# A change to a kernel

A Trainium2 kernel in Tile for eight cores. Each change is traced through the code before it is run; then its result is given, and at the end why.

## The inputs

From the reference program:

~~~python
kernel_name = 'mk_adj_resnorm_d2_adj_r2_97401a'
~~~

The reference program's inputs, by name, type and shape, before any split over the cores:

~~~text
x: bfloat16 [8, 1024, 384]
adj: bfloat16 [8, 1024, 1024]
L0_gnn_Wq: bfloat16 [384, 384]
L0_gnn_Wk: bfloat16 [384, 384]
L0_gnn_Wv: bfloat16 [384, 384]
L0_gnn_bv: bfloat16 [384]
L0_gnn_Wo: bfloat16 [384, 384]
L0_gnn_bo: bfloat16 [384]
L1_gnn_Wq: bfloat16 [384, 384]
L1_gnn_Wk: bfloat16 [384, 384]
L1_gnn_Wv: bfloat16 [384, 384]
L1_gnn_bv: bfloat16 [384]
L1_gnn_Wo: bfloat16 [384, 384]
L1_gnn_bo: bfloat16 [384]
~~~

## The kernel

This version passes the check below.

~~~python
import concourse.bass as bass
from concourse import mybir
from concourse.masks import make_identity
AF = mybir.ActivationFunctionType
OP = mybir.AluOpType
BF = mybir.dt.bfloat16
F32 = mybir.dt.float32
NTOK, D, H = 1024, 384, 12
SCALE = D ** -0.5
EPS = 1e-5
PE_BIAS = (0,)
POOL_MUL = (7,)
RANKS = ("core_a", "core_b", "hbm")
def input_shard_spec():
    return {"x": (RANKS, None, None), "adj": (RANKS, None, None)}
def kernel(tc, ins, outs):
    nc = tc.nc
    out = outs[0]
    from contextlib import ExitStack
    with ExitStack() as es:
        cp = es.enter_context(tc.tile_pool(name="const", bufs=1))
        pp = es.enter_context(tc.tile_pool(name="pring", bufs=10))
        ep = es.enter_context(tc.tile_pool(name="every", bufs=2))
        wp = es.enter_context(tc.tile_pool(name="work", bufs=2))
        ps_s = es.enter_context(tc.tile_pool(name="ps_s", bufs=3, space=bass.MemoryType.PSUM))
        ps_o = es.enter_context(tc.tile_pool(name="ps_o", bufs=1, space=bass.MemoryType.PSUM))
        xT0 = cp.tile([128, 3, NTOK], BF, name="xT0")
        xT1 = xT0
        xn0 = cp.tile([128, 8, D], BF, name="xn0")
        xn1 = cp.tile([128, 8, D], BF, name="xn1")
        adjT = cp.tile([128, 8, NTOK], BF, name="adjT")
        W = {}
        x = ins["x"]
        adj = ins["adj"]
        for l in range(2):
            for n in ("Wq", "Wk", "Wv", "Wo"):
                W[n, l] = cp.tile([128, 3, D], BF, name=f"{n}{l}")
        def loadw(n, l, lo=0, hi=D):
            nc.sync.dma_start_transpose(out=W[n, l][:, :, lo:hi], in_=ins[f"L{l}_gnn_{n}"][lo:hi, :])
        def loadx(c):
            nc.sync.dma_start_transpose(out=xT0[:, :, c * 512:(c + 1) * 512], in_=x[0, c * 512:(c + 1) * 512, :])
        def loada(c, k0, k1):
            nc.sync.dma_start_transpose(out=adjT[:, k0:k1, c * 512:(c + 1) * 512],
                                        in_=adj[0, c * 512:(c + 1) * 512, k0 * 128:k1 * 128])
        loadw("Wq", 0, 0, 128)
        loadw("Wk", 0, 0, 128)
        loadx(0)
        loada(0, 0, 4)
        loadw("Wv", 0)
        loadx(1)
        loada(0, 4, 8)
        loadw("Wq", 0, 128, 384)
        loadw("Wk", 0, 128, 384)
        loada(1, 0, 8)
        loadw("Wo", 0)
        for n in ("Wq", "Wk", "Wv", "Wo"):
            loadw(n, 1)
        nc.sync.dma_start(out=xn0[:], in_=x[0].rearrange("(a p) d -> p a d", p=128))
        bvt, cpad = {}, {}
        for l in range(2):
            bvt[l] = cp.tile([128, 3], BF, name=f"bv{l}")
            nc.scalar.dma_start(out=bvt[l][:], in_=ins[f"L{l}_gnn_bv"].rearrange("(a p) -> p a", p=128))
        bo = cp.tile([1, 2, D], BF, name="bo")
        for l in range(2):
            nc.scalar.dma_start(out=bo[:, l, :], in_=ins[f"L{l}_gnn_bo"].rearrange("(a p) -> a p", a=1))
        ident = cp.tile([128, 128], BF, name="ident")
        ident2 = cp.tile([128, 128], BF, name="ident2")
        make_identity(nc, ident[:])
        nc.gpsimd.tensor_scalar(ident2[:], ident[:], 2.0, 0.0, OP.mult, OP.add)
        idb = [ident2, ident]
        ones = cp.tile([128, 128], BF, name="ones")
        nc.gpsimd.memset(ones[:], 1.0)
        sel = cp.tile([128, 128], BF, name="sel")
        nc.gpsimd.memset(sel[:], 0.0)
        nc.gpsimd.memset(sel[0:1, :], 1.0)
        half = cp.tile([128, 4], F32, name="half")
        nc.gpsimd.memset(half[:], -0.5)
        for l in range(2):
            cpad[l] = cp.tile([128, D], BF, name=f"cpad{l}")
            nc.gpsimd.memset(cpad[l][:], 0.0)
        qT = cp.tile([128, 3, NTOK], BF, name="qT")
        kT = cp.tile([128, 2, 3, NTOK], BF, name="kT")
        V = cp.tile([128, 2, 8, D], BF, name="V")
        OT = cp.tile([128, 3, NTOK], BF, name="OT")
        EK = [kt for kt in range(8) if kt not in PE_BIAS]
        E = cp.tile([128, 2, len(EK), NTOK], BF, name="E")
        mine = xn0
        def stile():
            return ps_s.tile([128, 2, 512], F32, name="S")
        def exp_bias(kt, c):
            cs = slice(c * 512, (c + 1) * 512)
            e1 = wp.tile([128, 512], F32, name="e1")
            i = EK.index(kt)
            nc.scalar.activation(e1[:], adjT[:, kt, cs], AF.Exp)
            nc.gpsimd.tensor_tensor(E[:, 0, i, cs], e1[:], e1[:], OP.mult)
            nc.gpsimd.tensor_copy(E[:, 1, i, cs], e1[:])
        def rowbias(l):
            p = stile()[:, 0, :]
            for j in range(3):
                nc.tensor.matmul(p[0:1, 0:D], bvt[l][:, j:j + 1], W["Wo", l][:, j, :], start=(j == 0), stop=(j == 2))
            nc.vector.tensor_tensor(cpad[l][0:1, :], p[0:1, 0:D], bo[0:1, l, :], OP.add)
        def qk_proj(l, xT, g, c, act=False):
            p = stile()
            for i, wn in enumerate(("Wq", "Wk")):
                for j in range(3):
                    nc.tensor.matmul(p[:, i, :], W[wn, l][:, j, g * 128:(g + 1) * 128], xT[:, j, c * 512:(c + 1) * 512],
                                     start=(j == 0), stop=(j == 2))
            nc.vector.tensor_scalar_mul(qT[:, g, c * 512:(c + 1) * 512], p[:, 0, :], SCALE)
            if act:
                nc.scalar.copy(kT[:, l, g, c * 512:(c + 1) * 512], p[:, 1, :])
            else:
                nc.vector.tensor_copy(kT[:, l, g, c * 512:(c + 1) * 512], p[:, 1, :])
        def v_proj(l, xT, t):
            p = stile()
            for i in range(2):
                for j in range(3):
                    nc.tensor.matmul(p[:, i, 0:D], xT[:, j, (t + i) * 128:(t + i + 1) * 128], W["Wv", l][:, j, :],
                                     start=(j == 0), stop=(j == 2))
            nc.vector.tensor_copy(V[:, l, t:t + 2, :], p[:, :, 0:D])
        def scores(l, c, g, kt):
            P = pp.tile([128, 4, 512], BF, name="P")
            cs = slice(c * 512, (c + 1) * 512)
            pe = kt in PE_BIAS
            Ss = []
            for hp in range(2):
                S = stile()
                Ss.append(S)
                for i in range(2):
                    r = 32 * (2 * hp + i)
                    nc.tensor.matmul(S[:, i, :], kT[r:r + 32, l, g, kt * 128:(kt + 1) * 128],
                                     qT[r:r + 32, g, cs], start=True, stop=not pe)
            for hp in range(2):
                S = Ss[hp]
                if pe:
                    for i in range(2):
                        nc.tensor.matmul(S[:, i, :], idb[l][:], adjT[:, kt, cs], start=False, stop=True)
                Ph = P[:, 2 * hp:2 * hp + 2, :]
                nc.scalar.activation(Ph, S[:], AF.Exp)
                if not pe:
                    eng = nc.gpsimd if kt in POOL_MUL else nc.vector
                    eng.tensor_tensor(Ph, Ph, E[:, l, EK.index(kt), cs].unsqueeze(1).broadcast_to([128, 2, 512]), OP.mult)
            return P
        def av(l, g, kt, P, O, Z, first, last):
            for h in range(4):
                hh = 4 * g + h
                nc.tensor.matmul(O[32 * h:32 * h + 32, :], V[:, l, kt, hh * 32:hh * 32 + 32], P[:, h, :],
                                 start=first, stop=last, skip_group_check=True)
            for h in range(4):
                nc.tensor.matmul(Z[32 * h:32 * h + 32, :], ones[:, 0:32], P[:, h, :],
                                 start=first, stop=last, skip_group_check=True)
        def normalize(c, g, O, Z):
            T1 = wp.tile([128, 512], F32, name="T1")
            R = wp.tile([128, 16], F32, name="R")
            nc.vector.transpose(T1[:], Z[:])
            nc.vector.reciprocal(R[:], T1[:].rearrange("p (b k) -> p b k", k=32)[:, :, 0])
            T2 = wp.tile([128, 512], F32, name="T2")
            nc.vector.transpose(T2[:], R[:].unsqueeze(2).broadcast_to([128, 16, 32]))
            nc.vector.tensor_tensor(OT[:, g, c * 512:(c + 1) * 512], O[:], T2[:], OP.mult)
        LAG = 2
        def attention(l, c, order):
            done = {}
            seq = [(g, kt) for g in range(3) for kt in [k for gg, k in order if gg == g]]
            pos = 0
            cur = {}
            def drain(lag):
                nonlocal pos
                while pos < 24 and seq[pos] in done and len(done) - pos > lag:
                    g, kt = seq[pos]
                    if pos % 8 == 0:
                        cur["O"] = ps_o.tile([128, 512], F32, name="O")
                        cur["Z"] = ps_o.tile([128, 512], F32, name="Z")
                    av(l, g, kt, done[g, kt], cur["O"], cur["Z"], pos % 8 == 0, pos % 8 == 7)
                    if pos % 8 == 7:
                        normalize(c, g, cur["O"], cur["Z"])
                    pos += 1
            for g, kt in order:
                done[g, kt] = scores(l, c, g, kt)
                drain(LAG)
                yield
            drain(0)
        def finish(l, c, t, dst):
            tt = 4 * c + t
            y = stile()[:, 0, 0:D]
            for g in range(3):
                nc.tensor.matmul(y, OT[:, g, tt * 128:(tt + 1) * 128], W["Wo", l][:, g, :],
                                 start=(g == 0), stop=False)
            nc.tensor.matmul(y, ident[:], (xn0 if l == 0 else xn1)[:, tt, :], start=False, stop=False)
            nc.tensor.matmul(y, sel[:], cpad[l][:], start=False, stop=True)
            st = wp.tile([128, 6], F32, name="st")
            mv = wp.tile([128, 2], F32, name="mv")
            rs = wp.tile([128, 1], F32, name="rs")
            ve = wp.tile([128, 1], F32, name="ve")
            nc.vector.bn_stats(st[:], y)
            nc.vector.bn_aggr(mv[:], st[:])
            nc.vector.tensor_scalar_add(ve[:], mv[:, 1:2], EPS)
            nc.gpsimd.tensor_tensor(rs[:], ve[:], half[:, 0:1], OP.pow)
            nc.vector.tensor_scalar(dst, y, mv[:, 0:1], rs[:], OP.subtract, OP.mult)
        def to_xT(tt):
            p = stile()[:, 0, :].bitcast(BF)
            for j in range(3):
                nc.tensor.transpose(p[:, j * 128:(j + 1) * 128], xn1[:, tt, j * 128:(j + 1) * 128], ident[:])
            nc.vector.tensor_copy(xT1[:, :, tt * 128:(tt + 1) * 128], p[:, 0:D].rearrange("p (j k) -> p j k", j=3))
        ORD0 = [(g, kt) for g in range(3) for kt in range(8)]
        ORD1 = ([(0, kt) for kt in range(4)] + [(1, kt) for kt in range(4)] + [(0, kt) for kt in range(4, 8)]
                + [(1, kt) for kt in range(4, 8)] + [(2, kt) for kt in range(8)])
        qk_proj(0, xT0, 0, 0, act=True)
        at = attention(0, 0, ORD0)
        next(at)
        v_proj(0, xT0, 0)
        v_proj(0, xT0, 2)
        qk_proj(0, xT0, 0, 1)
        for kt in range(8):
            if kt in EK:
                exp_bias(kt, 0)
        v_proj(0, xT0, 4)
        v_proj(0, xT0, 6)
        for g in (1, 2):
            for c in range(2):
                qk_proj(0, xT0, g, c)
        for kt in range(8):
            if kt in EK:
                exp_bias(kt, 1)
        rowbias(0)
        rowbias(1)
        def run(at):
            for _ in at:
                pass
        def close0(c):
            for t in range(4):
                finish(0, c, t, xn1[:, 4 * c + t, :])
                to_xT(4 * c + t)
            for g in range(3):
                qk_proj(1, xT1, g, c)
            for t in (0, 2):
                v_proj(1, xT1, 4 * c + t)
        run(at)
        close0(0)
        run(attention(0, 1, ORD0))
        close0(1)
        every = []
        for c in range(2):
            run(attention(1, c, ORD1 if c == 0 else ORD0))
            for t in range(4):
                finish(1, c, t, mine[:, 4 * c + t, :])
            for h in range(2):
                ev = ep.tile([128, 8, 2 * D], BF, name="every")
                with tc.collective(replica_groups=[list(range(8))], shared_outs=[ev[:]], sems=1) as cc:
                    (recv,) = cc.sems
                    cc.remote_dma_broadcast_einops(ev[:], mine[:, 4 * c + 2 * h:4 * c + 2 * h + 2, :].rearrange("p t d -> p (t d)"),
                                                   remote_sem=recv, repeat="R p f -> S p R f")
                    cc.wait_inc(recv, 16, acquire=[ev[:]])
                r0 = c * 512 + h * 256
                for r in range(8):
                    eng = nc.sync if r % 2 == 0 else nc.scalar
                    eng.dma_start(out=out[r, r0:r0 + 256, :].rearrange("(t p) d -> p t d", p=128),
                                  in_=ev[:, r, :].rearrange("p (t d) -> p t d", t=2))
~~~

## The check

Each version is built for the chip and then run in the instruction-level simulator with its race detector on. The run must end, and the outputs must be finite and agree with the reference within bounds. A version can fail by a data race, a semaphore race, a deadlock, NaN or inf, wrong values, a read of memory that it has not written, or a refusal by the build. The simulator fills memory that was never written with NaN and refuses most reads of bytes that still belong to an earlier tile. Tile gives a tile its slot at its first write; tiles of one tag take their slots in the order in which the code first writes them, while other ready work may be reordered; a deadlock over slots is found when the kernel is built.

## Change 1, to the kernel above

~~~diff
--- before.py
+++ after.py
@@ -8,8 +8,8 @@
 NTOK, D, H = 1024, 384, 12
 SCALE = D ** -0.5
 EPS = 1e-5
-PE_BIAS = (0,)
-POOL_MUL = (7,)
+POOL_MUL = (6,)
+NP = 14
 RANKS = ("core_a", "core_b", "hbm")
 def input_shard_spec():
     return {"x": (RANKS, None, None), "adj": (RANKS, None, None)}
@@ -19,10 +19,11 @@
     from contextlib import ExitStack
     with ExitStack() as es:
         cp = es.enter_context(tc.tile_pool(name="const", bufs=1))
-        pp = es.enter_context(tc.tile_pool(name="pring", bufs=10))
-        ep = es.enter_context(tc.tile_pool(name="every", bufs=2))
+        pp = es.enter_context(tc.tile_pool(name="pring", bufs=NP))
+        ep = es.enter_context(tc.tile_pool(name="every", bufs=1))
         wp = es.enter_context(tc.tile_pool(name="work", bufs=2))
         ps_s = es.enter_context(tc.tile_pool(name="ps_s", bufs=3, space=bass.MemoryType.PSUM))
+        ps_m = es.enter_context(tc.tile_pool(name="ps_m", bufs=1, space=bass.MemoryType.PSUM))
         ps_o = es.enter_context(tc.tile_pool(name="ps_o", bufs=1, space=bass.MemoryType.PSUM))
         xT0 = cp.tile([128, 3, NTOK], BF, name="xT0")
         xT1 = xT0
@@ -82,48 +83,51 @@
         kT = cp.tile([128, 2, 3, NTOK], BF, name="kT")
         V = cp.tile([128, 2, 8, D], BF, name="V")
         OT = cp.tile([128, 3, NTOK], BF, name="OT")
-        EK = [kt for kt in range(8) if kt not in PE_BIAS]
-        E = cp.tile([128, 2, len(EK), NTOK], BF, name="E")
+        E1 = cp.tile([128, 8, NTOK], BF, name="E1")
+        E = [adjT, E1]
         mine = xn0
-        def stile():
-            return ps_s.tile([128, 2, 512], F32, name="S")
-        def exp_bias(kt, c):
+        def on_pe(l, c, g, kt):
+            return kt == 0 or (l == 0 and c == 0 and g == 0 and kt < 4)
+        def mtile():
+            return ps_m.tile([128, 512], F32, name="misc")
+        def exp_bias(kt, c, eng):
             cs = slice(c * 512, (c + 1) * 512)
             e1 = wp.tile([128, 512], F32, name="e1")
-            i = EK.index(kt)
             nc.scalar.activation(e1[:], adjT[:, kt, cs], AF.Exp)
-            nc.gpsimd.tensor_tensor(E[:, 0, i, cs], e1[:], e1[:], OP.mult)
-            nc.gpsimd.tensor_copy(E[:, 1, i, cs], e1[:])
+            eng.tensor_tensor(E[0][:, kt, cs], e1[:], e1[:], OP.mult)
+            nc.gpsimd.tensor_copy(E[1][:, kt, cs], e1[:])
         def rowbias(l):
-            p = stile()[:, 0, :]
+            p = mtile()
             for j in range(3):
                 nc.tensor.matmul(p[0:1, 0:D], bvt[l][:, j:j + 1], W["Wo", l][:, j, :], start=(j == 0), stop=(j == 2))
             nc.vector.tensor_tensor(cpad[l][0:1, :], p[0:1, 0:D], bo[0:1, l, :], OP.add)
-        def qk_proj(l, xT, g, c, act=False):
-            p = stile()
-            for i, wn in enumerate(("Wq", "Wk")):
-                for j in range(3):
-                    nc.tensor.matmul(p[:, i, :], W[wn, l][:, j, g * 128:(g + 1) * 128], xT[:, j, c * 512:(c + 1) * 512],
-                                     start=(j == 0), stop=(j == 2))
-            nc.vector.tensor_scalar_mul(qT[:, g, c * 512:(c + 1) * 512], p[:, 0, :], SCALE)
-            if act:
-                nc.scalar.copy(kT[:, l, g, c * 512:(c + 1) * 512], p[:, 1, :])
+        def proj(l, xT, wn, g, c, p, act=False):
+            for j in range(3):
+                nc.tensor.matmul(p, W[wn, l][:, j, g * 128:(g + 1) * 128], xT[:, j, c * 512:(c + 1) * 512],
+                                 start=(j == 0), stop=(j == 2))
+            if wn == "Wq":
+                nc.vector.tensor_scalar_mul(qT[:, g, c * 512:(c + 1) * 512], p, SCALE)
+            elif act:
+                nc.scalar.copy(kT[:, l, g, c * 512:(c + 1) * 512], p)
             else:
-                nc.vector.tensor_copy(kT[:, l, g, c * 512:(c + 1) * 512], p[:, 1, :])
+                nc.vector.tensor_copy(kT[:, l, g, c * 512:(c + 1) * 512], p)
+        def q_proj(l, xT, g, c):
+            proj(l, xT, "Wq", g, c, mtile()[:])
+        def k_proj(l, xT, g, c):
+            proj(l, xT, "Wk", g, c, mtile()[:])
         def v_proj(l, xT, t):
-            p = stile()
-            for i in range(2):
-                for j in range(3):
-                    nc.tensor.matmul(p[:, i, 0:D], xT[:, j, (t + i) * 128:(t + i + 1) * 128], W["Wv", l][:, j, :],
-                                     start=(j == 0), stop=(j == 2))
-            nc.vector.tensor_copy(V[:, l, t:t + 2, :], p[:, :, 0:D])
+            p = mtile()
+            for j in range(3):
+                nc.tensor.matmul(p[:, 0:D], xT[:, j, t * 128:(t + 1) * 128], W["Wv", l][:, j, :],
+                                 start=(j == 0), stop=(j == 2))
+            nc.vector.tensor_copy(V[:, l, t, :], p[:, 0:D])
         def scores(l, c, g, kt):
             P = pp.tile([128, 4, 512], BF, name="P")
             cs = slice(c * 512, (c + 1) * 512)
-            pe = kt in PE_BIAS
+            pe = on_pe(l, c, g, kt)
             Ss = []
             for hp in range(2):
-                S = stile()
+                S = ps_s.tile([128, 2, 512], F32, name="S")
                 Ss.append(S)
                 for i in range(2):
                     r = 32 * (2 * hp + i)
@@ -133,124 +137,179 @@
                 S = Ss[hp]
                 if pe:
                     for i in range(2):
-                        nc.tensor.matmul(S[:, i, :], idb[l][:], adjT[:, kt, cs], start=False, stop=True)
+                        nc.tensor.matmul(S[:, i, :], idb[l][:], adjT0[:, cs] if kt == 0 else adjT[:, kt, cs],
+                                         start=False, stop=True)
                 Ph = P[:, 2 * hp:2 * hp + 2, :]
                 nc.scalar.activation(Ph, S[:], AF.Exp)
                 if not pe:
                     eng = nc.gpsimd if kt in POOL_MUL else nc.vector
-                    eng.tensor_tensor(Ph, Ph, E[:, l, EK.index(kt), cs].unsqueeze(1).broadcast_to([128, 2, 512]), OP.mult)
+                    eng.tensor_tensor(Ph, Ph, E[l][:, kt, cs].unsqueeze(1).broadcast_to([128, 2, 512]), OP.mult)
             return P
-        def av(l, g, kt, P, O, Z, first, last):
+        def av(l, g, kt, P, OZ, half, first, last):
+            qs = slice(half * 256, (half + 1) * 256)
             for h in range(4):
                 hh = 4 * g + h
-                nc.tensor.matmul(O[32 * h:32 * h + 32, :], V[:, l, kt, hh * 32:hh * 32 + 32], P[:, h, :],
-                                 start=first, stop=last, skip_group_check=True)
+                nc.tensor.matmul(OZ[32 * h:32 * h + 32, 0:256], V[:, l, kt, hh * 32:hh * 32 + 32], P[:, h, qs],
+                                 start=first, stop=False, skip_group_check=True)
             for h in range(4):
-                nc.tensor.matmul(Z[32 * h:32 * h + 32, :], ones[:, 0:32], P[:, h, :],
-                                 start=first, stop=last, skip_group_check=True)
-        def normalize(c, g, O, Z):
-            T1 = wp.tile([128, 512], F32, name="T1")
-            R = wp.tile([128, 16], F32, name="R")
-            nc.vector.transpose(T1[:], Z[:])
+                nc.tensor.matmul(OZ[32 * h:32 * h + 32, 256:512], ones[:, 0:32], P[:, h, qs],
+                                 start=False, stop=last, skip_group_check=True)
+        def normalize(c, g, half, OZ):
+            T1 = wp.tile([128, 256], F32, name="T1")
+            R = wp.tile([128, 8], F32, name="R")
+            T2 = wp.tile([128, 256], F32, name="T2")
+            nc.vector.transpose(T1[:], OZ[:, 256:512])
             nc.vector.reciprocal(R[:], T1[:].rearrange("p (b k) -> p b k", k=32)[:, :, 0])
-            T2 = wp.tile([128, 512], F32, name="T2")
-            nc.vector.transpose(T2[:], R[:].unsqueeze(2).broadcast_to([128, 16, 32]))
-            nc.vector.tensor_tensor(OT[:, g, c * 512:(c + 1) * 512], O[:], T2[:], OP.mult)
-        LAG = 2
-        def attention(l, c, order):
-            done = {}
-            seq = [(g, kt) for g in range(3) for kt in [k for gg, k in order if gg == g]]
-            pos = 0
-            cur = {}
-            def drain(lag):
-                nonlocal pos
-                while pos < 24 and seq[pos] in done and len(done) - pos > lag:
-                    g, kt = seq[pos]
-                    if pos % 8 == 0:
-                        cur["O"] = ps_o.tile([128, 512], F32, name="O")
-                        cur["Z"] = ps_o.tile([128, 512], F32, name="Z")
-                    av(l, g, kt, done[g, kt], cur["O"], cur["Z"], pos % 8 == 0, pos % 8 == 7)
-                    if pos % 8 == 7:
-                        normalize(c, g, cur["O"], cur["Z"])
-                    pos += 1
-            for g, kt in order:
-                done[g, kt] = scores(l, c, g, kt)
-                drain(LAG)
-                yield
-            drain(0)
-        def finish(l, c, t, dst):
-            tt = 4 * c + t
-            y = stile()[:, 0, 0:D]
+            nc.vector.transpose(T2[:], R[:].unsqueeze(2).broadcast_to([128, 8, 32]))
+            q0 = c * 512 + half * 256
+            nc.vector.tensor_tensor(OT[:, g, q0:q0 + 256], OZ[:, 0:256], T2[:], OP.mult)
+        KT_AV = [kt for kt in range(8) if kt not in POOL_MUL] + list(POOL_MUL)
+        done = {}
+        avq = []
+        open_ = {}
+        closed = set()
+        bgq = []
+        state = dict(step=0)
+        def add_av(l, c, stream):
             for g in range(3):
-                nc.tensor.matmul(y, OT[:, g, tt * 128:(tt + 1) * 128], W["Wo", l][:, g, :],
-                                 start=(g == 0), stop=False)
-            nc.tensor.matmul(y, ident[:], (xn0 if l == 0 else xn1)[:, tt, :], start=False, stop=False)
+                if g in stream:
+                    avq.extend((l, c, g, kt, (0, 1)) for kt in KT_AV)
+                else:
+                    avq.extend((l, c, g, kt, (h,)) for h in range(2) for kt in KT_AV)
+        def emit_av(cap, lag):
+            n = 0
+            while avq and n < cap:
+                l, c, g, kt, halves = avq[0]
+                if (l, c, g, kt) not in done or state["step"] - done[l, c, g, kt][1] < lag:
+                    break
+                first, last = kt == KT_AV[0], kt == KT_AV[-1]
+                if first and n and len(halves) == 1:
+                    break
+                avq.pop(0)
+                P = done[l, c, g, kt][0]
+                for h in halves:
+                    if first:
+                        open_[l, c, g, h] = (ps_m if len(halves) == 2 and h == 1 else ps_o).tile(
+                            [128, 512], F32, name="misc" if len(halves) == 2 and h == 1 else "OZ")
+                    av(l, g, kt, P, open_[l, c, g, h], h, first, last)
+                    n += 1
+                    if last:
+                        normalize(c, g, h, open_.pop((l, c, g, h)))
+                        closed.add((l, c, g, h))
+                if last and len(halves) == 1:
+                    break
+        def emit_bg(k):
+            while bgq and k > 0 and bgq[0][0]():
+                bgq.pop(0)[1]()
+                k -= 1
+        def steps(l, c, order, cap=3, lag=2, bg=1):
+            for n, (g, kt) in enumerate(order):
+                done[l, c, g, kt] = (scores(l, c, g, kt), state["step"])
+                state["step"] += 1
+                emit_av(cap, lag)
+                emit_bg(bg(n) if callable(bg) else bg)
+        def chunk_done(l, c):
+            return lambda: all((l, c, g, h) in closed for g in range(3) for h in range(2))
+        ysb = {}
+        def finish_mm(l, tt):
+            p = mtile()
+            y = p[:, 0:D]
+            ts_ = slice(tt * 128, (tt + 1) * 128)
+            for g in range(3):
+                nc.tensor.matmul(y, OT[:, g, ts_], W["Wo", l][:, g, :], start=(g == 0), stop=False)
             nc.tensor.matmul(y, sel[:], cpad[l][:], start=False, stop=True)
+            ys = wp.tile([128, D], F32, name="ys")
+            nc.vector.tensor_tensor(ys[:], y, (xn0 if l == 0 else xn1)[:, tt, :], OP.add)
+            return ys
+        def finish(l, tt, dst):
+            ys = finish_mm(l, tt)
             st = wp.tile([128, 6], F32, name="st")
             mv = wp.tile([128, 2], F32, name="mv")
             rs = wp.tile([128, 1], F32, name="rs")
             ve = wp.tile([128, 1], F32, name="ve")
-            nc.vector.bn_stats(st[:], y)
+            nc.vector.bn_stats(st[:], ys[:])
             nc.vector.bn_aggr(mv[:], st[:])
             nc.vector.tensor_scalar_add(ve[:], mv[:, 1:2], EPS)
             nc.gpsimd.tensor_tensor(rs[:], ve[:], half[:, 0:1], OP.pow)
-            nc.vector.tensor_scalar(dst, y, mv[:, 0:1], rs[:], OP.subtract, OP.mult)
+            nc.vector.tensor_scalar(dst[:, tt, :], ys[:], mv[:, 0:1], rs[:], OP.subtract, OP.mult)
         def to_xT(tt):
-            p = stile()[:, 0, :].bitcast(BF)
+            pb = mtile()[:].bitcast(BF)
             for j in range(3):
-                nc.tensor.transpose(p[:, j * 128:(j + 1) * 128], xn1[:, tt, j * 128:(j + 1) * 128], ident[:])
-            nc.vector.tensor_copy(xT1[:, :, tt * 128:(tt + 1) * 128], p[:, 0:D].rearrange("p (j k) -> p j k", j=3))
+                nc.tensor.transpose(pb[:, j * 128:(j + 1) * 128], xn1[:, tt, j * 128:(j + 1) * 128], ident[:])
+            nc.vector.tensor_copy(xT1[:, :, tt * 128:(tt + 1) * 128],
+                                  pb[:, 0:D].rearrange("p (j k) -> p j k", j=3))
+        def close0(c):
+            cond = chunk_done(0, c)
+            fs = [lambda t=t: finish(0, 4 * c + t, xn1) for t in range(4)]
+            fs += [lambda t=t: to_xT(4 * c + t) for t in range(4)]
+            fs += [lambda g=g: k_proj(1, xT1, g, c) for g in range(2)]
+            fs += [lambda t=t: v_proj(1, xT1, 4 * c + t) for t in range(4)]
+            fs += [lambda: k_proj(1, xT1, 2, c)]
+            fs += [lambda g=g: q_proj(1, xT1, g, c) for g in range(3)]
+            bgq.extend((cond, f) for f in fs)
+        coll = {}
+        def send(i):
+            ev = ep.tile([128, 8, 2 * D], BF, name="every")
+            stk = ExitStack()
+            cc = stk.enter_context(tc.collective(replica_groups=[list(range(8))], shared_outs=[ev[:]], sems=1))
+            (recv,) = cc.sems
+            cc.remote_dma_broadcast_einops(ev[:], mine[:, 2 * i:2 * i + 2, :].rearrange("p t d -> p (t d)"),
+                                           remote_sem=recv, repeat="R p f -> S p R f")
+            coll[i] = (ev, stk, cc, recv)
+        def store(i):
+            ev, stk, cc, recv = coll.pop(i)
+            cc.wait_inc(recv, 16, acquire=[ev[:]])
+            stk.close()
+            for r in range(8):
+                eng = nc.sync if (r % 2 == 0 or i < 2) else nc.scalar
+                eng.dma_start(out=out[r, i * 256:(i + 1) * 256, :].rearrange("(t p) d -> p t d", p=128),
+                              in_=ev[:, r, :].rearrange("p (t d) -> p t d", t=2))
         ORD0 = [(g, kt) for g in range(3) for kt in range(8)]
         ORD1 = ([(0, kt) for kt in range(4)] + [(1, kt) for kt in range(4)] + [(0, kt) for kt in range(4, 8)]
                 + [(1, kt) for kt in range(4, 8)] + [(2, kt) for kt in range(8)])
-        qk_proj(0, xT0, 0, 0, act=True)
-        at = attention(0, 0, ORD0)
-        next(at)
-        v_proj(0, xT0, 0)
-        v_proj(0, xT0, 2)
-        qk_proj(0, xT0, 0, 1)
-        for kt in range(8):
-            if kt in EK:
-                exp_bias(kt, 0)
-        v_proj(0, xT0, 4)
-        v_proj(0, xT0, 6)
-        for g in (1, 2):
+        always = lambda: True
+        adjT0 = adjT[:, 0, :]
+        for l in range(2):
             for c in range(2):
-                qk_proj(0, xT0, g, c)
-        for kt in range(8):
-            if kt in EK:
-                exp_bias(kt, 1)
-        rowbias(0)
-        rowbias(1)
-        def run(at):
-            for _ in at:
-                pass
-        def close0(c):
-            for t in range(4):
-                finish(0, c, t, xn1[:, 4 * c + t, :])
-                to_xT(4 * c + t)
-            for g in range(3):
-                qk_proj(1, xT1, g, c)
-            for t in (0, 2):
-                v_proj(1, xT1, 4 * c + t)
-        run(at)
-        close0(0)
-        run(attention(0, 1, ORD0))
-        close0(1)
-        every = []
-        for c in range(2):
-            run(attention(1, c, ORD1 if c == 0 else ORD0))
-            for t in range(4):
-                finish(1, c, t, mine[:, 4 * c + t, :])
-            for h in range(2):
-                ev = ep.tile([128, 8, 2 * D], BF, name="every")
-                with tc.collective(replica_groups=[list(range(8))], shared_outs=[ev[:]], sems=1) as cc:
-                    (recv,) = cc.sems
-                    cc.remote_dma_broadcast_einops(ev[:], mine[:, 4 * c + 2 * h:4 * c + 2 * h + 2, :].rearrange("p t d -> p (t d)"),
-                                                   remote_sem=recv, repeat="R p f -> S p R f")
-                    cc.wait_inc(recv, 16, acquire=[ev[:]])
-                r0 = c * 512 + h * 256
-                for r in range(8):
-                    eng = nc.sync if r % 2 == 0 else nc.scalar
-                    eng.dma_start(out=out[r, r0:r0 + 256, :].rearrange("(t p) d -> p t d", p=128),
-                                  in_=ev[:, r, :].rearrange("p (t d) -> p t d", t=2))
+                add_av(l, c, (2,) if c == 1 else ())
+        with tc.manual_schedule(engines={mybir.EngineType.PE}):
+            p0 = ps_s.tile([128, 2, 512], F32, name="S")
+            proj(0, xT0, "Wq", 0, 0, p0[:, 0, :])
+            proj(0, xT0, "Wk", 0, 0, p0[:, 1, :], act=True)
+            for kt in range(4, 8):
+                exp_bias(kt, 0, nc.vector)
+            bgq.extend((always, f) for f in
+                       [lambda: k_proj(0, xT0, 0, 1)] + [lambda t=t: v_proj(0, xT0, t) for t in range(8)])
+            for g in (1, 2):
+                bgq.append((always, lambda g=g: k_proj(0, xT0, g, 0)))
+                bgq.append((always, lambda g=g: q_proj(0, xT0, g, 0)))
+                bgq.append((always, lambda g=g: k_proj(0, xT0, g, 1)))
+                if g == 1:
+                    bgq.extend((always, lambda kt=kt: exp_bias(kt, 0, nc.gpsimd)) for kt in range(1, 4))
+            bgq.extend((always, lambda g=g: q_proj(0, xT0, g, 1)) for g in range(3))
+            bgq.extend((always, lambda l=l: rowbias(l)) for l in range(2))
+            bgq.extend((always, lambda kt=kt: exp_bias(kt, 1, nc.gpsimd)) for kt in range(1, 8))
+            steps(0, 0, ORD0, bg=lambda n: 2)
+            close0(0)
+            steps(0, 1, ORD0, bg=lambda n: 1 if n < 21 else 0)
+            emit_bg(99)
+            close0(1)
+            steps(1, 0, ORD1, bg=lambda n: 2 if n < 8 else 1)
+            emit_bg(99)
+            cond = chunk_done(1, 0)
+            bgq.extend((cond, lambda t=t: finish(1, t, mine)) for t in range(4))
+            bgq.append((cond, lambda: send(0)))
+            bgq.extend([(cond, lambda: None)] * 5)
+            bgq.append((cond, lambda: store(0)))
+            bgq.append((cond, lambda: send(1)))
+            steps(1, 1, ORD0)
+            emit_bg(99)
+            emit_av(99, 0)
+            emit_av(99, 0)
+            assert not avq and not bgq
+            store(1)
+            for i in (2, 3):
+                finish(1, 2 * i, mine)
+                finish(1, 2 * i + 1, mine)
+                send(i)
+                store(i)
~~~

### Trace

1. Hunks in order.
 - Constants: `PE_BIAS` goes, `POOL_MUL = (6,)`, `NP = 14`.
 - Pools: `pring` 10 to 14, `every` 2 to 1, new PSUM pool `ps_m` with one buffer.
 - Bias: `E = [adjT, E1]`, so the squared exponential overwrites `adjT` in place; `on_pe` chooses the PE path.
 - `mtile()` hands out the tag `misc`; the projections, `v_proj`, `rowbias`, `finish_mm` and `to_xT` use it.
 - `av`/`normalize`: O and Z share one bank per 256-query half.
 - Queues: `avq`, `bgq`, `emit_av`, `emit_bg`, `steps`; a streamed group opens one `OZ` tile and one `misc` tile.
 - Residual is added on VectorE into `ys`; the collective is split into `send` and `store`.
 - The main body sits under `tc.manual_schedule(engines={mybir.EngineType.PE})`.

2. Space. In PSUM, `S` is 4 KiB, so two banks times three; `OZ` and `misc` take one each: 6 + 1 + 1 = 8 banks. That is exactly what the Trainium skill's PSUM page gives per partition. The sum also leaves no room for a second `misc` bank. In SBUF, E goes from 28 to 16 KiB, the P ring grows by 16 KiB, `every` shrinks by 12 KiB, `ys` adds 3 KiB, and T1 and T2 shrink. The total falls.

3. Can the in-place write of `adjT` destroy raw values still needed? The PE path reads raw kt 0 always, and raw kt 1..3 for l=0, c=0, g=0, which are steps 1..3. `bgq` holds 1 + 8 items, then three g=1 projections (indices 9..11), then `exp_bias` 1..3 (indices 12..14). At two per step those come out at steps 6, 6, 7. The first use of `E[0]` for kt 1 is step 9. kt 0 is never overwritten, and `exp_bias(kt, 0, nc.vector)` for kt 4..7 precedes step 4. `E1[:, 0]` is unwritten, but `kt == 0` always takes the PE path. Order holds.

4. Are projections there in time? Index 0, `k_proj(0, xT0, 0, 1)`, comes at step 0, and kt 4 needs it at step 4. g=1 is ready at step 5 for step 8. Group 2 has indices 15..17, by step 8, for step 16. Chunk-1 queries are indices 18..20, and chunk-1 biases 23..29 end at step 14, before step 24. The initial queue of 30 items is empty after step 14.

5. O and Z in one bank. O matmuls carry `start=first` and Z matmuls `start=False`. By the PSUM page, a first matmul clears the bits of the whole bank on the quadrants it writes. All four O starts, one per quadrant, precede the first Z matmuls, which then overwrite; later ones add. Both groups accumulate correctly.

6. `emit_av` by hand, with n the global step. It runs with `state["step"]` = n+1 and lag 2, so a tile of step s is usable from n = s+1. `KT_AV` is 0,1,2,3,4,5,7,6.
 - g0: n=1..6 emit kt 0..5; n=7 none; n=8 kt 7, 6 and the break. Half 1: n=9 three, n=10 three, n=11 two.
 - g1 (tiles 8..15): n=12 three, 13 two, 14 one, 15 none, 16 two; half 1 at 17, 18, 19.
 - g2 (tiles 16..23): 20, 21, 22, none at 23, 24; half 1 at 25, 26, 27.
 So chunk (0,0) closes at n=27, local step 3 of `steps(0, 1, ...)`.

7. P ring. In ORD0 at most about ten tiles are live. In ORD1 starting at n=48, group 0's second half starts at n=61, when tiles 48..61 are live: 14, equal to `NP`. Releases come in that same step. The ring holds.

8. `close0(0)` in the background: 4 `finish`, 4 `to_xT`, 2 `k_proj`, 4 `v_proj`, 1 `k_proj`, 3 `q_proj`, 18 items. With `1 if n < 21 else 0` and the condition first true at local 3, they leave one each at local 3..20. The eighteenth, `q_proj(1, xT1, 2, 0)`, is emitted at local 20, global n=44. Each of them takes `mtile()`, except that nothing else holds `misc` before the streamed group opens. When does that group open?

9. Chunk (0,1), tiles from 24. g0: n=28 three, 29 two, 30 one, 31 none, 32 two, then 33, 34, 35. g1 (tiles 32..39): 36, 37, 38, none at 39, 40, then 41, 42, 43 with the break on `last and len(halves) == 1`. g2 is in `stream` for c=1, so at n=44 its first entry (tile 40, usable from 41) opens half 0 in `ps_o` and half 1 in `ps_m` as `misc`. Two entries go per step: n=44 tiles 40, 41; n=45 tiles 42, 43; n=46 tiles 44, 45; n=47 none, since kt 7 is step 47; n=48 kt 7 and 6, then `normalize`.

10. Collision at n=44. `steps` calls `emit_av(cap, lag)` before `emit_bg(...)`. Thus the streamed half takes the only `misc` slot first, and the following `q_proj(1, xT1, 2, 0)` asks for `misc` with its first matmul. The slot frees only after `normalize` of half 1, which needs the accumulation matmuls emitted at n=45..48. All those are PE instructions after the `q_proj` matmul in code order. With PE held to code order, as the argument `engines={mybir.EngineType.PE}` indicates, the `q_proj` matmul waits for a release by matmuls queued behind it. The cycle does not depend on timing.

11. Could two call sites be separate tags? Both carry `name="misc"` in `ps_m`; a second bank would exceed the eight of step 2. The implementation of `manual_schedule` is not printed; if PE could be reordered, the projection could slide past n=48, since its query columns are first needed at group 2 of layer 1.

12. Remaining places. Layer 1: `close0(1)` starts at n=48 after the stream has closed, and its 18 items leave by local 9; kt 4 of g0 at local 8 has its keys from local 4. Chunk (1,0) closes at n=75; its `finish`, `send` and `store` items end at n=86, before the next stream at n=92, so that one meets no `misc` request. `store(0)` precedes `send(1)` for the single `every` slot. `half` is shadowed only inside `av` and `normalize`; `finish` reads the outer tile. These close.

13. Weighing: the one fault is the slot cycle on `misc` at global step 44, certain once PE follows code order, and it arises in scheduling, before any value is computed. The forecast is a deadlock that the build should report; the uncertainty is only how strictly the PE order is kept.

Verdict before the run: it deadlocks (chance of passing: 10 in 100).

### Result

The version deadlocked.

~~~text
concourse.bass_interp.DeadlockException: Deadlock detected!
Tile misc_1736 (needed by I-1737, InstMatmult from kernel.py::106) is waiting for a slot of tag 'misc' (without tag= or offset=, a tile's tag is its name) of pool 'ps_m' (bufs=1); all of that tag's slots are held by misc_1711.
If the tiles on a line above must be live at the same time, raise bufs= for their tag or give some of them another tag.
Core 0, ins I-1738, InstMatmult from kernel.py::106 deadlocked waiting for instruction I-1737, InstMatmult from kernel.py::106 to start in instruction I-1738
Core 0, ins I-1739, InstMatmult from kernel.py::106 deadlocked waiting for instruction I-1738, InstMatmult from kernel.py::106 to start in instruction I-1739
Core 0, ins I-1740, InstTensorScalarPtr from kernel.py::109 deadlocked waiting for instruction I-1739, InstMatmult from kernel.py::106 to complete in instruction I-1740
Core 0, ins I-1743, InstMatmult from kernel.py::134 deadlocked waiting for instruction I-1739, InstMatmult from kernel.py::106 to start in instruction I-1743
Core 0, ins I-1744, InstMatmult from kernel.py::134 deadlocked waiting for instruction I-1743, InstMatmult from kernel.py::134 to start in instruction I-1744
Core 0, ins I-1746, InstMatmult from kernel.py::134 deadlocked waiting for instruction I-1744, InstMatmult from kernel.py::134 to start in instruction I-1746
Core 0, ins I-1748, InstActivation from kernel.py::143 deadlocked waiting for instruction I-1743, InstMatmult from /o
~~~

## Trying a fix

Step 10 found it. `misc_1711` is the streamed half's accumulator; `misc_1736`, needed by I-1737 at line 106, is `q_proj(1, xT1, 2, 0)`, as I-1740 at line 109 confirms. The eighteenth background item must leave before local step 20; the layer 1 stream of step 12 needs no change.

~~~diff
--- before.py
+++ after.py
@@ -292,5 +292,5 @@
             steps(0, 0, ORD0, bg=lambda n: 2)
             close0(0)
-            steps(0, 1, ORD0, bg=lambda n: 1 if n < 21 else 0)
+            steps(0, 1, ORD0, bg=lambda n: 2 if n < 8 else 1)
             emit_bg(99)
             close0(1)
~~~

The condition first holds at local 3, so locals 3..7 take ten items and locals 8..15 the other eight. The queue is empty five steps before the stream opens at local 20. Their queries and transposed inputs overwrite only chunk 0 data whose layer 0 readers are already emitted, and no memory is added. The main remaining risk is a hidden fault in the collective left open between `send` and `store`. Chance of passing: 77 in 100.

The patched version passed the check.

The run confirms that the cycle is gone and that the collective left open between `send` and `store` passes; the patched version was not run on a chip. The patch cures the fault and gives up only the even spread of items over local 3 to 20. "must leave before local step 20" is too strong: leaving after the stream closes at step 48 would also do, since layer 1 first reads those queries at step 64.

## Why change 1 failed

The deciding rule is that a tag with one slot gives it to a later tile only after the last use of the earlier one; the message and the code both carry it. An engine held to code order therefore cannot take a request for that tag placed between the first and the last matmul of the accumulation that holds it.

Before the change, projections drew from the three-slot tag `S`, while `O` and `Z` had tags of their own, so no projection shared a tag with an open accumulation across steps.

On a chip. The build stops while the instructions are being ordered, so no program exists and nothing reaches a chip.

The trace in hindsight. Steps 8 to 10 decided it and hold on a recount. Steps 10 and 11 rested on the unprinted `manual_schedule`; the message settles that doubt, since the PE matmuls wait for one another to start in code order. In step 6 "none at 23, 24", and in step 9 "none at 39, 40", hold only when read as one empty step, 23 or 39: tile 23 is usable at n=24 and tile 39 at n=40, and kt 7 and 6 are emitted there, which is what lets half 1 run at 25 to 27 and at 41 to 43. The stream of chunk (1,1), which step 12 clears, opens at 92, after the last queued item at 86; the patched version keeps that arrangement.

To carry over. When a long-lived accumulator borrows the single slot of a tag that background work also uses, and the engine's order is held, count the step at which it opens and closes and the step of every queued request for that tag.
